# A change to a kernel

A Trainium2 kernel in Tile for eight cores. Each change is traced through the code before it is run; then its result is given, and at the end why.

## The inputs

From the reference program:

~~~python
kernel_name = 'mk_seq_preln_d1_jaxref_r4_1d669d'
~~~

The reference program's inputs, by name, type and shape, before any split over the cores:

~~~text
L0_attn_x: bfloat16 [8, 1024, 256]
L0_attn_ln_g: bfloat16 [256]
L0_attn_ln_b: bfloat16 [256]
L0_attn_W_in: bfloat16 [256, 1024]
L0_attn_conv_w: bfloat16 [512, 1, 4]
L0_attn_conv_b: bfloat16 [512]
L0_attn_W_xproj: bfloat16 [512, 96]
L0_attn_W_dt: bfloat16 [64, 512]
L0_attn_b_dt: bfloat16 [512]
L0_attn_A_log: bfloat16 [512, 16]
L0_attn_D_param: bfloat16 [512]
L0_attn_W_out: bfloat16 [512, 256]
L0_ffn_Wg: bfloat16 [256, 8]
L0_ffn_bg: bfloat16 [8]
L0_ffn_W1: bfloat16 [8, 256, 512]
L0_ffn_b1: bfloat16 [8, 512]
L0_ffn_W2: bfloat16 [8, 512, 256]
L0_ffn_b2: bfloat16 [8, 256]
L0_ffn_gamma: bfloat16 [256]
L0_ffn_beta: bfloat16 [256]
~~~

## The kernel

This version passes the check below.

~~~python
import contextlib
from concourse import mybir
from concourse.masks import make_identity
F = mybir.ActivationFunctionType
A = mybir.AluOpType
BF = mybir.dt.bfloat16
F32 = mybir.dt.float32
ET = mybir.EngineType
TCS = [256, 256, 256, 128, 128]
NCH = len(TCS)
OFF = [sum(TCS[:i]) for i in range(NCH)]
NTS = [t // 128 for t in TCS]
SPU = [512 // t for t in TCS]
UPK = [16 // k for k in SPU]
NUS = [4 * k for k in UPK]
QUICK = [False, False, True, True, True]
GU = [sum(NUS[:i]) for i in range(NCH + 1)]
NST = 16
SEQ = 1024
EPS = 1e-5
def input_shard_spec():
    return {"L0_attn_x": (("core_a", "core_b", "hbm"), None, None)}
def kernel(tc, ins, outs):
    nc = tc.nc
    V, S, P, T = nc.vector, nc.scalar, nc.gpsimd, nc.tensor
    out = outs[0]
    p = {k.replace("L0_", ""): v for k, v in ins.items()}
    x = p["attn_x"]
    events = []
    def at(t, f, *a):
        events.append((t, len(events), f, a))
    with contextlib.ExitStack() as es:
        cst = es.enter_context(tc.sbuf_pool(name="cst", bufs=1))
        sb = es.enter_context(tc.sbuf_pool(name="sb", bufs=2))
        ps = es.enter_context(tc.psum_pool(name="ps", bufs=1))
        def mm():
            return ps.tile([128, 512], F32, name="mm", tag="mm", bufs=3)
        xt = cst.tile([128, 8, 256], BF, name="xt")
        xv = x[0, :, :].rearrange("(b q) d -> q b d", q=128)
        Win = cst.tile([128, 2, 1024], BF, name="Win")
        winv = p["attn_W_in"][:, :].rearrange("(k q) n -> q k n", q=128)
        rows = cst.tile([16, 128], BF, name="rows")
        cwr = sb.tile([1, 2048], BF, name="cwr", tag="dg", bufs=4)
        nk = cst.tile([128, 512], BF, name="nk")
        V.memset(nk[:], -1.0 / 256)
        nc.sync.dma_start(out=xt[:, 0:2, :], in_=xv[:, 0:2, :])
        nc.scalar.dma_start(out=Win[:, :, 0:512], in_=winv[:, :, 0:512])
        nc.sync.dma_start(out=cwr[:], in_=p["attn_conv_w"][:, :, :].rearrange("a b c -> b (a c)"))
        r0 = 0
        rowidx = {}
        for nm, ap, eng in (("g", p["attn_ln_g"], nc.sync), ("b", p["attn_ln_b"], nc.sync), ("cb", p["attn_conv_b"], nc.scalar), ("bdt", p["attn_b_dt"], nc.sync), ("D", p["attn_D_param"], nc.sync)):
            k = ap.shape[0] // 128
            eng.dma_start(out=rows[r0:r0 + k, :], in_=ap[:].rearrange("(k q) -> k q", q=128))
            rowidx[nm] = r0
            r0 += k
        nc.scalar.dma_start(out=Win[:, :, 512:], in_=winv[:, :, 512:])
        Alog = cst.tile([128, 4, NST], BF, name="Alog")
        nc.gpsimd.dma_start(out=Alog[:], in_=p["attn_A_log"][:, :].rearrange("(k q) n -> q k n", q=128))
        Wxp = cst.tile([128, 4, 96], BF, name="Wxp")
        nc.sync.dma_start(out=Wxp[:], in_=p["attn_W_xproj"][:, :].rearrange("(k q) n -> q k n", q=128))
        Wdt = cst.tile([64, 512], BF, name="Wdt")
        nc.sync.dma_start(out=Wdt[:], in_=p["attn_W_dt"][:, :])
        nc.sync.dma_start(out=xt[:, 2:8, :], in_=xv[:, 2:8, :])
        I = cst.tile([128, 128], BF, name="I")
        I2 = cst.tile([128, 128, 2], BF, name="I2")
        ones = cst.tile([1, 128], BF, name="ones")
        mhalf = cst.tile([128, 16], F32, name="mhalf")
        zz = cst.tile([128, 8], F32, name="zz")
        sel = cst.tile([8, 8, 128], BF, name="sel")
        sel1 = cst.tile([8, 8, 128], BF, name="sel1")
        vec = cst.tile([128, 16], F32, name="vec")
        cws = sb.tile([128, 4, 512], BF, name="cws", tag="Cb", bufs=4)
        dD = cst.tile([128, 4, 128], BF, name="dD")
        Wc = [cst.tile([128, 2, 512], BF, name=f"Wc{k}") for k in range(4)]
        u = cst.tile([128, 4, SEQ], BF, name="u")
        z = cst.tile([128, 4, SEQ], BF, name="z")
        dl = cst.tile([128, 4, SEQ], BF, name="dl")
        hT = cst.tile([128, 2, 4 + SEQ], BF, name="hT")
        xr = cst.tile([128, 8, 256], BF, name="xr")
        h = cst.tile([128, 8, 256], BF, name="h")
        Bt = cst.tile([128, 8, 16], BF, name="Bt")
        Aneg = cst.tile([128, 4, NST], F32, name="Aneg")
        bs = cst.tile([128, 8, 6], F32, name="bs")
        mv = cst.tile([128, 8, 2], F32, name="mv")
        q = cst.tile([128, 2, 8], F32, name="q")
        qk = cst.tile([128, 4, 8], F32, name="qk")
        cdram = nc.dram_tensor("cdram", [NST, SEQ], BF)
        st = [dict() for _ in range(NCH)]
        W = {}
        def col(nm, i):
            return vec[:, rowidx[nm] + i:rowidx[nm] + i + 1]
        def consts0():
            V.memset(mhalf[:], -0.5)
            V.memset(zz[:], 0.0)
            V.memset(ones[:], 1.0)
            V.memset(hT[:, :, 0:4], 0.0)
            make_identity(nc, I[:])
        at(-5.0, consts0)
        def warm(n):
            pt = ps.tile([128, 512], F32, name="acc", tag="acc", bufs=1)
            for i in range(n):
                T.matmul(pt[:], lhsT=nk[:, 0:128], rhs=nk[:], start=True, stop=True)
        def vecs():
            pr = mm()
            T.matmul(pr[:, 0:16], lhsT=rows[:, :], rhs=I[:16, :16], start=True, stop=True)
            V.tensor_copy(vec[:], pr[:, 0:16])
        def cwp(k):
            pt = mm()
            T.matmul(pt[:], lhsT=ones[:], rhs=cwr[:].rearrange("o (c k) -> o k c", k=4)[:, k, :], start=True, stop=True)
            S.activation(cws[:, k, :], pt[:], F.Copy)
        def wcmul(i):
            k, kt = i // 2, i % 2
            (P if i in (3, 5) else V).tensor_tensor(Wc[k][:, kt, :], Win[:, kt, 0:512], cws[:, k, :], A.mult)
        def late_loads(after):
            def ld(name, shape, src):
                t = cst.tile(shape, BF, name=name)
                i = nc.sync.dma_start(out=t[:], in_=src)
                tc.add_manual_dep(i.ins, after.ins.name, mybir.DependencyInfo(mybir.DependencyClass.Sync, mybir.DependencyReason.DATA), reason="late load")
                W[name] = t
            ld("b1", [8, 512], p["ffn_b1"][:, :])
            ld("Wout", [128, 4, 256], p["attn_W_out"][:, :].rearrange("(k q) n -> q k n", q=128))
            ld("Wg", [128, 2, 8], p["ffn_Wg"][:, :].rearrange("(k q) n -> q k n", q=128))
            ld("b2", [8, 256], p["ffn_b2"][:, :])
            ld("gam", [128, 256], p["ffn_gamma"][:].rearrange("(a d) -> a d", a=1).broadcast_to([128, 256]))
            ld("bet", [128, 256], p["ffn_beta"][:].rearrange("(a d) -> a d", a=1).broadcast_to([128, 256]))
            ld("bg", [1, 8], p["ffn_bg"][:].rearrange("(a d) -> a d", a=1))
            ld("W1", [128, 8, 2, 512], p["ffn_W1"][:, :, :].rearrange("e (k q) f -> q e k f", q=128))
            ld("W2", [128, 8, 4, 256], p["ffn_W2"][:, :, :].rearrange("e (k q) f -> q e k f", q=128))
        def lateconst():
            V.tensor_copy(I2[:], I[:].rearrange("q (t o) -> q t o", o=1).broadcast_to([128, 128, 2]))
            P.tensor_scalar(sel[:], I[0:8, 0:8].rearrange("q (e o) -> q e o", o=1).broadcast_to([8, 8, 128]), 1.0 / 256, None, A.mult)
            P.tensor_copy(sel1[:], I[0:8, 0:8].rearrange("q (e o) -> q e o", o=1).broadcast_to([8, 8, 128]))
            for k in range(4):
                P.tensor_scalar(dD[:, k, :], I[:], col("D", k), None, A.mult)
        def w1fold(e):
            pt = mm()
            T.matmul(pt[:], lhsT=nk[:, 0:128], rhs=W["W1"][:, e, 0, :], start=True, stop=False)
            T.matmul(pt[:], lhsT=nk[:, 0:128], rhs=W["W1"][:, e, 1, :], start=False, stop=False)
            T.matmul(pt[:], lhsT=sel[:, e, :], rhs=W["b1"][:, :], start=False, stop=True)
            vb = sb.tile([128, 512], BF, name="vb", bufs=2)
            S.activation(vb[:], pt[:], F.Copy)
            return vb
        def w1fold2(e, cell):
            nc.gpsimd.dma_start(out=W["W1"][:, e, :, :], in_=cell[e][:].rearrange("q (o f) -> q o f", o=1).broadcast_to([128, 2, 512]), accum_op=A.add)
        def pstat(lo, hi):
            for b in range(lo, hi):
                V.bn_stats(bs[:, b, :], xt[:, b, :])
            for b in range(lo, hi):
                V.bn_aggr(mv[:, b, :], bs[:, b, :])
            V.tensor_scalar(q[:, 0, lo:hi], mv[:, lo:hi, 1], 1.0 + EPS, EPS * EPS, A.mult, A.add)
            P.tensor_tensor(q[:, 0, lo:hi], q[:, 0, lo:hi], mhalf[:, :hi - lo], A.pow)
        def pq1(lo, hi):
            V.tensor_scalar(q[:, 1, lo:hi], mv[:, lo:hi, 1], EPS, None, A.add)
            P.tensor_tensor(q[:, 1, lo:hi], q[:, 1, lo:hi], mhalf[:, :hi - lo], A.pow)
        def ph(lo, hi):
            V.scalar_tensor_tensor(qk[:, 0, lo:hi], mv[:, lo:hi, 0], -1.0, q[:, 0, lo:hi], A.mult, A.mult)
            for b in range(lo, hi):
                i = V.tensor_scalar(h[:, b, :], xt[:, b, :], q[:, 0, b:b + 1], qk[:, 0, b:b + 1], A.mult, A.add)
            return i
        def pxr(lo, hi):
            V.tensor_scalar(qk[:, 1, lo:hi], q[:, 1, lo:hi], 1.0, None, A.add)
            V.scalar_tensor_tensor(qk[:, 2, lo:hi], mv[:, lo:hi, 0], -1.0, q[:, 1, lo:hi], A.mult, A.mult)
            for b in range(lo, hi):
                V.tensor_scalar(xr[:, b, :], xt[:, b, :], qk[:, 1, b:b + 1], qk[:, 2, b:b + 1], A.mult, A.add)
        def phT(c, cell):
            pt = mm()
            for k in range(2):
                for b in range(2):
                    T.matmul(pt[:, k * 256 + b * 128:k * 256 + (b + 1) * 128], lhsT=h[:, 2 * c + b, k * 128:(k + 1) * 128], rhs=I[:], start=True, stop=True)
            cell["hT", c] = pt
        def phT2(c, cell):
            for k in range(2):
                V.tensor_scalar(hT[:, k, 4 + c * 256:260 + c * 256], cell["hT", c][:, k * 256:(k + 1) * 256], col("g", k), col("b", k), A.mult, A.add)
        def pu(c, kp, cell):
            pt = mm()
            t0 = c * 256
            for kk in range(2):
                k = 2 * kp + kk
                i = 0
                for tap in range(4):
                    for kt in range(2):
                        T.matmul(pt[:, kk * 256:(kk + 1) * 256], lhsT=Wc[tap][:, kt, k * 128:(k + 1) * 128], rhs=hT[:, kt, 1 + tap + t0:257 + tap + t0], start=i == 0, stop=i == 7)
                        i += 1
            cell["u", c, kp] = pt
        def pu2(c, kp, cell, func):
            for kk in range(2):
                k = 2 * kp + kk
                S.activation(u[:, k, c * 256:(c + 1) * 256], cell["u", c, kp][:, kk * 256:(kk + 1) * 256], func, bias=col("cb", k))
        def pz(c, kp, cell):
            pt = mm()
            for kk in range(2):
                k = 2 * kp + kk
                for kt in range(2):
                    T.matmul(pt[:, kk * 256:(kk + 1) * 256], lhsT=Win[:, kt, 512 + k * 128:512 + (k + 1) * 128], rhs=hT[:, kt, 4 + c * 256:260 + c * 256], start=kt == 0, stop=kt == 1)
            cell["z", c, kp] = pt
        def pz2(c, kp, cell, func):
            S.activation(z[:, 2 * kp:2 * kp + 2, c * 256:(c + 1) * 256], cell["z", c, kp][:].rearrange("q (k t) -> q k t", k=2), func)
        def pdbc(c, cell):
            ts = slice(c * 256, (c + 1) * 256)
            pt = mm()
            for k in range(4):
                T.matmul(pt[:96, :256], lhsT=Wxp[:, k, :], rhs=u[:, k, ts], start=k == 0, stop=k == 3)
            pb = mm()
            for b in range(2):
                for k in range(4):
                    T.matmul(pb[:, b * 16:(b + 1) * 16], lhsT=u[:, k, c * 256 + b * 128:c * 256 + (b + 1) * 128], rhs=Wxp[:, k, 64:80], start=k == 0, stop=k == 3)
            cell["dbc", c], cell["pB", c] = pt, pb
        def pdbc2(c, cell):
            ts = slice(c * 256, (c + 1) * 256)
            dbc = sb.tile([96, 256], BF, name="dbc")
            V.tensor_copy(dbc[:], cell["dbc", c][:96, :256])
            V.tensor_copy(Bt[:, 2 * c:2 * c + 2, :], cell["pB", c][:, :32].rearrange("q (b n) -> q b n", n=16))
            cell["dbcs", c] = dbc
            nc.sync.dma_start(out=cdram[:, ts], in_=dbc[80:96, :])
        def pdt(c, kp, cell):
            pt = mm()
            for kk in range(2):
                k = 2 * kp + kk
                T.matmul(pt[:, kk * 256:(kk + 1) * 256], lhsT=Wdt[:, k * 128:(k + 1) * 128], rhs=cell["dbcs", c][0:64, :], start=True, stop=True)
            cell["dt", c, kp] = pt
        def pdt2(c, kp, cell, func):
            for kk in range(2):
                k = 2 * kp + kk
                S.activation(dl[:, k, c * 256:(c + 1) * 256], cell["dt", c, kp][:, kk * 256:(kk + 1) * 256], func, bias=col("bdt", k))
        def aneg():
            S.activation(Aneg[:], Alog[:], F.Exp)
        def aneg2():
            V.tensor_scalar(Aneg[:], Aneg[:], -1.0, None, A.mult)
        def q0(c):
            d = st[c]
            o, n = OFF[c], TCS[c]
            d["du"] = sb.tile([128, 4, 256], BF, name="du", bufs=1)
            d["duT"] = sb.tile([128, 2, 512], BF, name="duT")
            V.tensor_tensor(d["du"][:, :, :n], dl[:, :, o:o + n], u[:, :, o:o + n], A.mult)
        def qT(c, b):
            d = st[c]
            pt = mm()
            for k in range(4):
                T.matmul(pt[:, k * 128:(k + 1) * 128], lhsT=d["du"][:, k, b * 128:(b + 1) * 128], rhs=I[:], start=True, stop=True)
            d["pT", b] = pt
        def qT2(c, b):
            if c == 0 and b == 0:
                V.tensor_copy(st[c]["duT"][:, b, :], st[c]["pT", b][:])
            else:
                S.activation(st[c]["duT"][:, b, :], st[c]["pT", b][:], F.Copy)
        def qg(c, b, lo=0, hi=8):
            if lo == 0:
                st[c].setdefault("dg", {})[b] = sb.tile([128, 8, 128, 2], BF, name="dg", tag="dg", bufs=4)
            V.tensor_tensor(
                st[c]["dg"][b][:, lo:hi], I2[:].rearrange("q t (o l) -> q o t l", o=1).broadcast_to([128, hi - lo, 128, 2]),
                Bt[:, OFF[c] // 128 + b, 2 * lo:2 * hi].rearrange("q (h o l) -> q h o l", o=1, l=2).broadcast_to([128, hi - lo, 128, 2]), A.mult)
        def qa0(c):
            a0 = sb.tile([128, 4, NST], F32, name="a0")
            V.tensor_tensor(a0[:], Aneg[:], dl[:, :, OFF[c]:OFF[c] + 1].broadcast_to([128, 4, NST]), A.mult)
            st[c]["a0"] = a0
        def qa1(c):
            S.activation(st[c]["a0"][:], st[c]["a0"][:], F.Exp)
        def qC(c):
            n = TCS[c]
            w = 2048 // n
            st[c]["Cb"] = []
            for j in range(16 // w):
                t = sb.tile([128, 2048], BF, name="Cb", tag="Cb", bufs=4)
                nc.sync.dma_start(out=t[:].rearrange("q (n t) -> q n t", t=n), in_=cdram[w * j:w * j + w, OFF[c]:OFF[c] + n].rearrange("(a n) t -> a n t", a=1).broadcast_to([128, w, n]))
                st[c]["Cb"].append(t)
        NR = 12
        def un(c, i):
            return i // UPK[c], SPU[c] * (i % UPK[c])
        def sbegin(c):
            d = st[c]
            d["carry"] = sb.tile([128, 4, NST], BF, name="carry")
            d["yz"] = sb.tile([128, 4, 256], BF, name="yz")
            if c == 0:
                pairs = [cst.tile([128, 1024], BF, name=f"rg{i}") for i in range(NR // 2)]
                W["ring"] = [pairs[i // 2][:, i % 2 * 512:i % 2 * 512 + 512] for i in range(NR)]
                for t in pairs:
                    V.memset(t[:].rearrange("q (n t) -> q n t", n=4)[:, :, 0:1], 0.0)
                fl = [xt[:].rearrange("q b d -> q (b d)")[:, i * 1024:(i + 1) * 1024] for i in range(2)]
                fl += [w[:].rearrange("q k c -> q (k c)") for w in Wc] + [Win[:, i, :] for i in range(2)] + [hT[:, i, 0:1024] for i in range(2)]
                W["a34"] = fl + [t[:] for t in pairs]
        def sexp(c, i):
            k, n0 = un(c, i)
            n = TCS[c]
            if c == 3:
                a = W["a34"][i]
                for j in range(4):
                    S.activation(a.rearrange("q (h s t) -> q h s t", h=2, t=128)[:, :, j, 1:], dl[:, k, OFF[c]:OFF[c] + 256].rearrange("q (h t) -> q h t", t=128)[:, :, 1:], F.Exp, scale=Aneg[:, k, n0 + j:n0 + j + 1])
                S.activation(a.rearrange("q (s t) -> q s t", t=128)[:, :, 0:1], zz[:].rearrange("q (n o) -> q n o", o=1), F.Copy)
                return
            a = W["ring"][(GU[c] + i) % NR].rearrange("q (n t) -> q n t", t=n)
            for j in range(SPU[c]):
                S.activation(a[:, j, 1:], dl[:, k, OFF[c] + 1:OFF[c] + n], F.Exp, scale=Aneg[:, k, n0 + j:n0 + j + 1])
        def scorr(c, k):
            st[c]["corr", k] = sb.tile([128, NST], BF, name="corr")
            P.tensor_tensor(st[c]["corr", k][:], st[c]["a0"][:, k, :], st[c - 1]["carry"][:, k, :], A.mult)
        def sm(c, i):
            d = st[c]
            k, n0 = un(c, i)
            m = ps.tile([128, 512], F32, name="m", tag="m", bufs=3)
            ops = []
            for j in range(SPU[c]):
                for b in range(NTS[c]):
                    n = n0 + j
                    ops.append((j * TCS[c] + b * 128, 128, d["duT"][:, b, k * 128:(k + 1) * 128], d["dg"][b][:, n // 2, :, n % 2]))
                if c > 0:
                    ops.append((j * TCS[c], 1, I[:], d["corr", k][:, n0 + j:n0 + j + 1]))
            for jj, (o, wd, lt, rh) in enumerate(ops):
                T.matmul(m[:, o:o + wd], lhsT=lt, rhs=rh, start=jj == 0, stop=jj == len(ops) - 1, skip_group_check=True)
            d["m", i] = m
        def sscan(c, i):
            d = st[c]
            if i % 4 == 0:
                d["s", i // 4] = sb.tile([128, 4, 512], BF, name="s", bufs=3)
            if c < 3:
                V.tensor_tensor_scan(d["s", i // 4][:, i % 4, :], W["ring"][(GU[c] + i) % NR], d["m", i][:], 0.0, A.mult, A.add)
            else:
                V.tensor_tensor_scan(d["s", i // 4][:, i % 4, :], W["a34"][i][:, (c - 3) * 512:(c - 2) * 512], d["m", i][:], 0.0, A.mult, A.add)
        def sr(c, i):
            d = st[c]
            k, n0 = un(c, i)
            n = TCS[c]
            r = sb.tile([128, 512], BF, name="r", bufs=6)
            eng = V if (i % 8 == 5 and c == 0) or (c == NCH - 1 and i in (11, 13, 15)) else P
            o = n0 * n % 2048
            eng.tensor_tensor(r[:], d["s", i // 4][:, i % 4, :], d["Cb"][n0 * n // 2048][:, o:o + 512], A.mult)
            d["r", i] = r
            if i % 4 == 3 and c + 1 < NCH:
                lo = SPU[c] * (i // 4 * 4 % UPK[c])
                P.tensor_copy(d["carry"][:, k, lo:lo + 4 * SPU[c]], d["s", i // 4][:].rearrange("q a (n t) -> q (a n) t", t=n)[:, :, n - 1])
        def sy(c, i):
            d = st[c]
            k, n0 = un(c, i)
            n, g = TCS[c], SPU[c]
            if i % 16 == 0:
                d["y"] = ps.tile([128, 512], F32, name="y", tag="y", bufs=1)
                for e in range(g):
                    T.matmul(d["y"][:, e * n:(e + 1) * n], lhsT=dD[:, k + e, :], rhs=u[:, k + e, OFF[c]:OFF[c] + n], start=e == 0, stop=False, skip_group_check=True)
            for j in range(g):
                T.matmul(d["y"][:, (k % g) * n:(k % g + 1) * n], lhsT=I[:], rhs=d["r", i][:, j * n:(j + 1) * n], start=False, stop=i % 16 == 15 and j == g - 1, skip_group_check=True)
        def syz(c, kp):
            d = st[c]
            n, g = TCS[c], SPU[c]
            V.tensor_tensor(d["yz"][:, g * kp:g * kp + g, :n], d["y"][:].rearrange("q (k t) -> q k t", k=g), z[:, g * kp:g * kp + g, OFF[c]:OFF[c] + n], A.mult)
        def ln_stats(c, src):
            d = st[c]
            NT, n = NTS[c], TCS[c]
            b_ = sb.tile([128, 2, 6], F32, name="bst2")
            m_ = sb.tile([128, 2, 2], F32, name="mv2")
            d["lq"] = sb.tile([128, 2, 2], F32, name="lq")
            d["lm"] = m_
            for b in range(NT):
                V.bn_stats(b_[:, b, :], src(b))
            for b in range(NT):
                V.bn_aggr(m_[:, b, :], b_[:, b, :])
            V.tensor_scalar(d["lq"][:, 0, :NT], m_[:, :NT, 1], EPS, None, A.add)
            P.tensor_tensor(d["lq"][:, 0, :NT], d["lq"][:, 0, :NT], mhalf[:, :NT], A.pow)
        def ln_nb(c):
            d = st[c]
            NT, n = NTS[c], TCS[c]
            V.scalar_tensor_tensor(d["lq"][:, 1, :NT], d["lm"][:, :NT, 0], -1.0, d["lq"][:, 0, :NT], A.mult, A.mult)
        def m1(c):
            d = st[c]
            NT, n = NTS[c], TCS[c]
            pt = mm()
            for b in range(NT):
                o = pt[:, b * 256:(b + 1) * 256]
                for k in range(4):
                    T.matmul(o, lhsT=d["yz"][:, k, b * 128:(b + 1) * 128], rhs=W["Wout"][:, k, :], start=k == 0, stop=False)
                T.matmul(o, lhsT=I[:], rhs=xr[:, OFF[c] // 128 + b, :], start=False, stop=True)
            d["p1"] = pt
        def m1b(c):
            d = st[c]
            NT, n = NTS[c], TCS[c]
            d["x2"] = sb.tile([128, 2, 256], F32, name="x2", bufs=1)
            S.activation(d["x2"][:].rearrange("q b d -> q (b d)")[:, :NT * 256], d["p1"][:, :NT * 256], F.Copy)
        def m2(c):
            d = st[c]
            NT, n = NTS[c], TCS[c]
            d["xf"] = sb.tile([128, 2, 256], BF, name="xf")
            d["x2b"] = sb.tile([128, 2, 256], BF, name="x2b")
            for b in range(NT):
                if c < NCH - 1:
                    S.activation(d["xf"][:, b, :], d["x2"][:, b, :], F.Identity, scale=d["lq"][:, 0, b:b + 1], bias=d["lq"][:, 1, b:b + 1])
                else:
                    V.tensor_scalar(d["xf"][:, b, :], d["x2"][:, b, :], d["lq"][:, 0, b:b + 1], d["lq"][:, 1, b:b + 1], A.mult, A.add)
            P.tensor_tensor(d["x2b"][:, :NT], d["x2"][:, :NT], W["bet"][:].rearrange("q (o d) -> q o d", o=1).broadcast_to([128, NT, 256]), A.add)
        def m3(c):
            d = st[c]
            NT, n = NTS[c], TCS[c]
            pt = mm()
            for k in range(2):
                for b in range(NT):
                    T.matmul(pt[:, k * n + b * 128:k * n + (b + 1) * 128], lhsT=d["xf"][:, b, k * 128:(k + 1) * 128], rhs=I[:], start=True, stop=True)
            d["p3"] = pt
        def m3b(c):
            d = st[c]
            NT, n = NTS[c], TCS[c]
            d["xfT"] = sb.tile([128, 2, 256], BF, name="xfT")[:, :, :n]
            d["xfp"] = sb.tile([128, 2, 256], BF, name="xfp")[:, :, :n]
            if c < NCH - 1:
                S.activation(d["xfT"], d["p3"][:, :2 * n].rearrange("q (k t) -> q k t", k=2), F.Copy)
            else:
                V.tensor_copy(d["xfT"], d["p3"][:, :2 * n].rearrange("q (k t) -> q k t", k=2))
            S.activation(d["xfp"], d["p3"][:, :2 * n].rearrange("q (k t) -> q k t", k=2), F.Copy, bias=1.0)
        def m4(c):
            d = st[c]
            NT, n = NTS[c], TCS[c]
            pt = mm()
            for b in range(NT):
                for k in range(2):
                    T.matmul(pt[:, b * 8:b * 8 + 8], lhsT=d["xfT"][:, k, b * 128:(b + 1) * 128], rhs=W["Wg"][:, k, :], start=k == 0, stop=False)
                T.matmul(pt[:, b * 8:b * 8 + 8], lhsT=ones[:], rhs=W["bg"][:], start=False, stop=True)
            d["p4"] = pt
        def m4b(c):
            d = st[c]
            NT, n = NTS[c], TCS[c]
            nt = NT
            lg = sb.tile([128, 2, 8], F32, name="lg")[:, :nt]
            top = sb.tile([128, 2, 8], F32, name="top")[:, :nt]
            d["lg"], d["top"] = lg, top
            d["ex"] = sb.tile([128, 2, 8], F32, name="ex")[:, :nt]
            V.tensor_copy(lg, d["p4"][:, :nt * 8].rearrange("q (b e) -> q b e", e=8))
            for b in range(nt):
                V.max(top[:, b, :], lg[:, b, :])
            V.tensor_tensor(d["ex"], lg, top[:, :, 0:1].broadcast_to([128, nt, 8]), A.subtract)
        def m4e(c):
            d = st[c]
            S.activation(d["ex"], d["ex"], F.Exp)
        def m4c(c):
            d = st[c]
            NT, n = NTS[c], TCS[c]
            nt = NT
            w = sb.tile([128, 2, 8], F32, name="w")[:, :nt]
            sm_ = sb.tile([128, 2, 1], F32, name="sm")[:, :nt]
            d["wb"] = sb.tile([128, 2, 8], BF, name="wb")[:, :nt]
            V.tensor_tensor(w, d["lg"], d["top"][:, :, 1:2].broadcast_to([128, nt, 8]), A.is_ge)
            V.tensor_tensor(w, w, d["ex"], A.mult)
            V.reduce_sum(sm_, w, axis=mybir.AxisListType.X)
            V.reciprocal(sm_, sm_[:])
            V.tensor_tensor(d["wb"], w, sm_.broadcast_to([128, nt, 8]), A.mult)
        def m5(c):
            d = st[c]
            NT, n = NTS[c], TCS[c]
            pw = mm()
            for b in range(NT):
                T.matmul(pw[:8, b * 128:(b + 1) * 128], lhsT=d["wb"][:, b, :], rhs=I[:], start=True, stop=True)
            d["pw"] = pw
        def m5b(c):
            d = st[c]
            NT, n = NTS[c], TCS[c]
            d["wT"] = sb.tile([8, 256], BF, name="wT")[:, :n]
            V.tensor_copy(d["wT"], d["pw"][:8, :n])
            if not QUICK[c]:
                dr = nc.dram_tensor(f"wdram{c}", [8, n], BF)
                nc.sync.dma_start(out=dr[:, :], in_=d["wT"])
                d["wB"] = sb.tile([128, 8, 256], BF, name="wB", bufs=1)[:, :, :n]
                nc.sync.dma_start(out=d["wB"], in_=dr[:, :].rearrange("(o e) t -> o e t", o=1).broadcast_to([128, 8, n]))
        def m6(c):
            d = st[c]
            NT, n = NTS[c], TCS[c]
            tag = "acc" if c < NCH - 1 else "y"
            d["acc"] = ps.tile([128, 512], F32, name=tag, tag=tag, bufs=1)
            for b in range(NT):
                o = d["acc"][:, b * 256:(b + 1) * 256]
                T.matmul(o, lhsT=d["wT"][:, b * 128:(b + 1) * 128], rhs=W["b2"][:], start=b == 0, stop=False, skip_group_check=True)
                T.matmul(o, lhsT=I[:], rhs=d["xf"][:, b, :], start=False, stop=False, skip_group_check=True)
        def wsel(c, e):
            n, g = TCS[c], SPU[c]
            pt = mm()
            for j in range(g):
                T.matmul(pt[:, j * n:(j + 1) * n], lhsT=sel1[:, e + j, :], rhs=st[c]["wT"], start=True, stop=True)
                st[c]["ws", e + j] = pt[:, j * n:(j + 1) * n]
        def mxe(c, e):
            d = st[c]
            n = TCS[c]
            xe = sb.tile([128, 2, 256], BF, name="xe", bufs=3)
            src = d["ws", e] if QUICK[c] else d["wB"][:, e, :]
            V.tensor_tensor(xe[:, :, :n], d["xfp"], src.rearrange("q (a t) -> q a t", a=1).broadcast_to([128, 2, n]), A.mult)
            d["xe", e] = xe
        def mw1(c, e, fp):
            d = st[c]
            n, g = TCS[c], SPU[c]
            pt = mm() if c < NCH - 1 or e % 2 else ps.tile([128, 512], F32, name="m", tag="m", bufs=3)
            for ff in range(g):
                fi = g * fp + ff
                for kt in range(2):
                    T.matmul(pt[:, ff * n:(ff + 1) * n], lhsT=W["W1"][:, e, kt, fi * 128:(fi + 1) * 128], rhs=d["xe", e][:, kt, :n], start=kt == 0, stop=kt == 1)
            d["ph", e, fp] = pt
        def mrelu(c, e, fp):
            d = st[c]
            hh = sb.tile([128, 512], BF, name="hh", bufs=4)
            if (c == NCH - 1 and e % 2):
                V.tensor_scalar(hh[:], d["ph", e, fp][:], 0.0, None, A.max)
            else:
                S.activation(hh[:], d["ph", e, fp][:], F.Relu)
            d["hh", e, fp] = hh
        def mw2(c, e, fp):
            d = st[c]
            n, g = TCS[c], SPU[c]
            last = e == 7 and fp == 4 // g - 1
            for b in range(NTS[c]):
                for ff in range(g):
                    T.matmul(d["acc"][:, b * 256:(b + 1) * 256], lhsT=d["hh", e, fp][:, ff * n + b * 128:ff * n + (b + 1) * 128], rhs=W["W2"][:, e, g * fp + ff, :], start=False, stop=last and b == NTS[c] - 1 and ff == g - 1, skip_group_check=True)
        def m9(c):
            d = st[c]
            NT, n = NTS[c], TCS[c]
            o = sb.tile([128, 2, 256], BF, name="o")
            d["o"] = o
            for b in range(NT):
                if c < NCH - 1:
                    S.activation(o[:, b, :], d["acc"][:, b * 256:(b + 1) * 256], F.Identity, scale=d["lq"][:, 0, b:b + 1], bias=d["lq"][:, 1, b:b + 1])
                else:
                    V.tensor_scalar(o[:, b, :], d["acc"][:, b * 256:(b + 1) * 256], d["lq"][:, 0, b:b + 1], d["lq"][:, 1, b:b + 1], A.mult, A.add)
        def m10(c):
            d = st[c]
            NT, n = NTS[c], TCS[c]
            o = d["o"]
            E = P if c < NCH - 1 else V
            E.tensor_tensor(o[:, :NT], o[:, :NT], W["gam"][:].rearrange("q (o d) -> q o d", o=1).broadcast_to([128, NT, 256]), A.mult)
            E.tensor_tensor(o[:, :NT], o[:, :NT], d["x2b"][:, :NT], A.add)
        def gather(c):
            d = st[c]
            NT, n = NTS[c], TCS[c]
            ev = sb.tile([128, 4096], BF, name="ev", bufs=1)[:, :8 * NT * 256].rearrange("q (r f) -> q r f", r=8)
            with tc.collective(replica_groups=[list(range(8))], shared_outs=[ev], sems=1) as cc:
                (recv,) = cc.sems
                cc.remote_dma_broadcast_einops(ev, d["o"][:].rearrange("q b d -> q (b d)")[:, :NT * 256], remote_sem=recv, repeat="R p f -> S p R f")
                cc.wait_inc(recv, 16, acquire=[ev])
            for b in range(NT):
                for hf in range(2 if c == NCH - 1 else 1):
                    w = 8 if c < NCH - 1 else 4
                    (nc.scalar if hf else nc.sync).dma_start(
                        out=out[hf * w:hf * w + w, OFF[c] + b * 128:OFF[c] + (b + 1) * 128, :].rearrange("r q d -> q r d"), in_=ev[:, hf * w:hf * w + w, b * 256:(b + 1) * 256])
        cell = {}
        at(-4.9, warm, 8)
        for k in range(4):
            at(-4.8 + .01 * k, cwp, k)
        at(-4.7, aneg)
        at(-4.6, pstat, 0, 2)
        def phf():
            late_loads(ph(0, 2))
        at(-4.5, phf)
        at(-4.4, vecs)
        at(-4.3, phT, 0, cell)
        at(-4.25, warm, 7)
        at(-3.84, aneg2)
        for i in range(8):
            at(-4.2 + 0.01 * i + (.2 if i > 3 else 0), wcmul, i)
        at(-4.1, phT2, 0, cell)
        at(-3.85, lateconst)
        for kp in range(2):
            at(-3.8 + .2 * kp, pu, 0, kp, cell)
            at(-3.7 + .2 * kp, pu2, 0, kp, cell, F.Silu)
        at(-3.2, pdbc, 0, cell)
        at(-3.15, pdbc2, 0, cell)
        for kp in range(2):
            at(-3.1 + .1 * kp, pdt, 0, kp, cell)
            at(-3.05 + .1 * kp, pdt2, 0, kp, cell, F.Softplus)
        at(-2.9, qC, 0)
        at(-2.8, qg, 0, 0, 0, 8)
        at(-2.8, qg, 0, 1, 0, 3)
        at(-2.7, q0, 0)
        at(0.05, qg, 0, 1, 3, 8)
        for b in range(2):
            at(-2.2 + .02 * b, qT, 0, b)
            at(-2.15 + .02 * b, qT2, 0, b)
        at(-2.1, sbegin, 0)
        U = 1.5
        TT = [U * GU[c] for c in range(NCH + 1)]
        L = U * 32
        for c in range(NCH):
            T0 = TT[c]
            if c > 0:
                at(T0 - 16 * U, sbegin, c)
                for k in range(4):
                    at(T0 + U * (UPK[c] * k - 3.2), scorr, c, k)
            for i in range(NUS[c]):
                t = T0 + U * i
                if c < 4:
                    at(max(t - U * (NR - 1.6), -2.0) if c < 3 else T0 + U * (1.3 * i - 12), sexp, c, i)
                at(max(t - U * 2, -1.9), sm, c, i)
                at(t, sscan, c, i)
                at(t + 0.3, sr, c, i)
                lag = U * (3.2 if c < NCH - 1 else max(1.8, 3.3 - .15 * i))
                at(t + lag + (1.7 if i == 16 else 0.21 if i == 17 else 0), sy, c, i)
                if i % 16 == 15:
                    at(t + lag + (2.4 if i == 15 and c < 3 else 1.4), syz, c, i // 16)
        def timeP(c, t):
            at(t, phT, c, cell)
            at(t + 1.2, phT2, c, cell)
            for kp in range(2):
                at(t + 2.6 + 2.4 * kp, pu, c, kp, cell)
                at(t + 8.0 + .01 * kp, pu2, c, kp, cell, F.Silu)
                at(t + 7.2 + 1.4 * kp, pz, c, kp, cell)
                at(t + 8.8 + .2 * kp, pz2, c, kp, cell, F.Silu)
            at(t + 12.3, pdbc, c, cell)
            at(t + 14.5, pdbc2, c, cell)
            for kp in range(2):
                at(t + 15.7 + .5 * kp, pdt, c, kp, cell)
                at(t + 17.5 + .01 * kp, pdt2, c, kp, cell, F.Softplus)
        def timeQ(c, tC):
            at(tC, qC, c)
            T0 = TT[c]
            at(T0 - 12, q0, c)
            for b in range(NTS[c]):
                at(T0 - 10.5 + .3 * b, qT, c, b)
                at(T0 - 9 + .3 * b, qT2, c, b)
                at(T0 - 11 + 3.2 * b, qg, c, b)
            at(T0 - 10.0, qa0, c)
            at(T0 - 8.0, qa1, c)
        def z0():
            for kp in range(2):
                pz2(0, kp, cell, F.Silu)
        at(0.1, pstat, 2, 4)
        at(1.6, ph, 2, 4)
        timeP(1, 3.0)
        for kp in range(2):
            at(3.0 + 8.7 + .2 * kp, pz, 0, kp, cell)
            at(3.0 + 9.1 + .2 * kp, pz2, 0, kp, cell, F.Silu)
        at(12.1, pstat, 4, 8)
        at(14.0, ph, 4, 8)
        timeP(2, 24.0)
        timeQ(1, 20.0)
        timeQ(2, TT[1] + 10)
        timeQ(3, TT[2] + 20)
        timeQ(4, TT[3] + 2)
        at(30.0, pq1, 0, 8)
        for b in range(8):
            at(33.0 + U * b, (lambda b=b: pxr(b, b + 1)))
        timeP(3, 2 * L + 1.0)
        for e in range(8):
            t = 22 + 6.5 * e
            def wf(e=e):
                cell[e] = w1fold(e)
            at(t, wf)
            at(t + 2.0, w1fold2, e, cell)
        def timeM(c, t, dte, span):
            last = c == NCH - 1
            at(t, m1, c)
            if last:
                at(t + .5, lambda: ln_stats(c, lambda b: st[c]["p1"][:, b * 256:(b + 1) * 256]))
                hops = (.8, 1.8, 2.0, 2.5, 3.0, 3.4, 4.2, 4.5, 5.0, 5.5, 6.0, 6.5)
            else:
                at(t + 3.3, lambda: ln_stats(c, lambda b: st[c]["x2"][:, b, :]))
                hops = (1.3, 6.3, 7.2, 8.8, 10.0, 11.5, 13.7, 14.6, 17.0, 18.0, 20.0, dte - 1.9)
                if QUICK[c]:
                    hops = tuple(.8 * v for v in hops[:-1]) + hops[-1:]
            for dt, f in zip(hops, (m1b, ln_nb, m2, m3, m3b, m4, m4b, m4e, m4c, m5, m5b, m6)):
                at(t + dt, f, c)
            te = t + dte
            x, y = (1.2, 1.7) if last else (2.0, 2.4)
            nf = 4 // SPU[c]
            for e in range(8):
                s = te + span * e
                if QUICK[c] and e % SPU[c] == 0:
                    at(s - x - .2, wsel, c, e)
                at(s - x, mxe, c, e)
                for fp in range(nf):
                    at(s + fp * span / nf, mw1, c, e, fp)
                    at(s + fp * span / nf + .7, mrelu, c, e, fp)
                    at(s + fp * span / nf + y, mw2, c, e, fp)
            tf = te + 7 * span + (nf - 1) * span / nf + y + (.6 if last else 2.0)
            at(tf, lambda: ln_stats(c, lambda b: st[c]["acc"][:, b * 256:(b + 1) * 256]))
            at(tf + (.5 if last else 2.5), ln_nb, c)
            at(tf + (.6 if last else 3.2), m9, c)
            at(tf + (.7 if last else 5.0), m10, c)
            print("MoE", c, round(t, 1), round(te, 1), round(tf, 1), [round(v, 1) for v in TT])
            return tf + (1 if last else 7)
        for c in range(NCH):
            tM = TT[c + 1] - U + U * (3.2 if c < NCH - 1 else 1.8) + 1.4 + (.6 if c == NCH - 1 else 1.2)
            te = timeM(c, tM, [27.5, 27.5, 18.5, 19.1, 8.0][c], [3.7, 3.2, 2.0, 1.0, 1.1][c])
            at(te, gather, c)
        events.sort(key=lambda e: e[:2])
        with tc.manual_schedule(engines={ET.Activation, ET.DVE, ET.PE, ET.Pool}):
            for _, _, f, a in events:
                f(*a)
~~~

## The check

Each version is built for the chip and then run in the instruction-level simulator with its race detector on. The run must end, and the outputs must be finite and agree with the reference within bounds. A version can fail by a data race, a semaphore race, a deadlock, NaN or inf, wrong values, a read of memory that it has not written, or a refusal by the build. The simulator fills memory that was never written with NaN and refuses most reads of bytes that still belong to an earlier tile. Tile gives a tile its slot at its first write; tiles of one tag take their slots in the order in which the code first writes them, while other ready work may be reordered; a deadlock over slots is found when the kernel is built.

## Change 1, to the kernel above

~~~diff
--- before.py
+++ after.py
@@ -577,7 +577,7 @@
             for i in range(NUS[c]):
                 t = T0 + U * i
                 if c < 4:
-                    at(max(t - U * (NR - 1.6), -2.0) if c < 3 else T0 + U * (1.3 * i - 12), sexp, c, i)
+                    at(max(t - U * (NR - 1.6), -2.0) if c < 3 else T0 + U * (1.25 * i - 9), sexp, c, i)
                 at(max(t - U * 2, -1.9), sm, c, i)
                 at(t, sscan, c, i)
                 at(t + 0.3, sr, c, i)
@@ -627,9 +627,9 @@
         at(30.0, pq1, 0, 8)
         for b in range(8):
             at(33.0 + U * b, (lambda b=b: pxr(b, b + 1)))
-        timeP(3, 2 * L + 1.0)
+        timeP(3, L + 1.0)
         for e in range(8):
-            t = 22 + 6.5 * e
+            t = (14.5, 21, 36, 41, 46.5, 59.5, 64.2, 69)[e]
             def wf(e=e):
                 cell[e] = w1fold(e)
             at(t, wf)
~~~

### Trace

1. Hunk one: the event time of `sexp` for c == 3 goes from `T0 + U * (1.3 * i - 12)` to `T0 + U * (1.25 * i - 9)`. It touches the `a34` buffers (`xt`, `Wc`, `Win`, `hT`, ring pairs). Hunk two: `timeP(3, ...)` starts at `L + 1.0` instead of `2 * L + 1.0`. It touches `hT`, `u`, `z`, `dl`, `Bt`, `cdram` for chunk 3, tag `dbc`, and PSUM tag `mm` (3 slots). Hunk three: the `w1fold` times become 14.5, 21, 36, 41, 46.5, 59.5, 64.2, 69. It touches `mm`, `vb` (2 slots) and `W1`.

2. Constants: GU = 0, 32, 64, 96, 112, 128; TT = 0, 48, 96, 144, 168, 192; L = 48. The event list is sorted, so these times decide program order on four engines.

3. Hunk one, producer before reader. `sexp(3,i)` is at 130.5 + 1.875i and `sscan(3,i)` at 144 + 1.5i: i=0 gives 130.5 and 144, i=8 gives 145.5 and 156, i=15 gives 158.6 and 166.5. Every write is traced before its scan. The c=4 scans start at 168, after all of them.

4. Do the later writes hit live ring slots? `a34[10+j]` is pair j, slots 2j and 2j+1. Their last c=2 use is at i=21+2j, scanned at 127.5+3j: j=0 at 127.5, j=5 at 142.5. The new writes are at 149.25 (j=0) to 158.6 (j=5). The scans precede them, so this closes.

5. `a34[0..9]` lie over `xt`, `Wc`, `Win` and `hT`. Last reads: `pxr` of `xt` at 43.5; with hunk two, `pu(3,1)` at 54.0 and `pz(3,1)` at 57.6. First overwrite is 130.5. This margin grew.

6. Hunk two, inputs. `phT(3)` at 49 reads `h[:, 6:8]`, written by `at(14.0, ph, 4, 8)`. `phT2` at 50.2 writes `hT` columns 772 to 1027; `pu` at 51.6 follows, and its three leading columns come from chunk 2 at 25.2. `u`, `z`, `dl` and `Bt` take chunk-3 ranges that no earlier phase uses. The `cdram` store at 63.5 precedes `qC(3)` at 116. The third and fourth `dbc` tiles wait on chunks 0 and 1, whose `pdt` reads are long past.

7. Hunk two, slots: can `mm` lock up beside MoE 0, which starts at 53.9? Order (read time in brackets): `w1fold(4)` 46.5 [46.5], `phT` 49 [50.2], `pu0` 51.6 [57.0], `m1` 53.9 [55.2], `pu1` 54.0 [57.01], `pz0` 56.2 [57.8], `pz1` 57.6 [58.0], `w1fold(5)` 59.5 [59.5], `pdbc` pair 61.3 [63.5], `m3` 62.7 [63.9], `w1fold(6)` 64.2, `pdt` 64.7 and 65.2 [66.5], `m4` 65.4 [67.6], `w1fold(7)` 69, `m5` 71.9.

8. Each tile needs one of the three slots free. One case to check: `pz0` at 56.2 may wait while `pu0` is held, whose reader `pu2` is traced at 57.0. Does ScalarE, before that reader, need PE work behind `pz0`? Between the two stands `sexp(1,16)` at 56.4, reusing the slot of `sscan(1,4)` at 54, fed by `sm(1,4)` at 51. `m1b` at 55.2 needs `m1` at 53.9. All of that PE work is ahead of `pz0`, so the wait ends. `pz1` needs `pu0`, `w1fold(5)` needs `pu1`, `m3` needs `w1fold(5)`, `pdt1` needs `m3`, `m4` needs `w1fold(6)`: all read earlier.

9. Hunk three, the earlier folds. `w1fold(0)` at 14.5 follows `pz(1,1)`, `pz(0,0)`, `pz(0,1)`; it needs the first, read at 12.0. `w1fold(1)` at 21 needs a `pdbc` tile, read at 17.5. Around 36: `w1fold(2)`, the `pdbc(2)` pair at 36.3, `qT(1,0)` 37.5, `qT(1,1)` 37.8. The last needs the first `pdbc` tile, copied at 38.5 on VectorE; the VectorE work ahead of it, such as `sscan(0,25)` at 37.5, needs `sm` at 34.5. No cycle. `w1fold(3)` at 41 needs `qT(1,0)`'s successor, read by 39.3; `w1fold(4)` can take the slot of `w1fold(3)`, read at 41.

10. `w1fold(0)` needs `sel` (lateconst, -3.85), `b1` and `W1`, loaded by DMAs named at -4.5 that depend only on `ph(0, 2)`. PE may stall for the load, but nothing in that load needs later PE work.

11. `w1fold2` runs 2.0 after each fold: the last at 71, while the first `mw1` is at 53.9+27.5 = 81.4. So accumulates precede their readers in program order and follow the fold's own reads. A `vb` slot returns after the DMA two folds back, issued already in every case (e=6 at 64.2 needs e=4 at 48.5). The Trainium skill's DMA page warns of accumulates beside other accesses of the same bytes; each e has its own slice, and Tile orders load, accumulate and read.

12. Removing chunk 3's tiles from 98 to 113 only makes the third-previous `mm` tile older there. No operand, shape or space changes.

13. Forecast: the change only reorders, and no inversion leads to a cycle. The riskiest place is `pz0` of chunk 3, traced before `pu0` is read by `at(t + 8.0 + .01 * kp, pu2, ...)`, whose predecessors need only earlier PE work. A pass is expected.

Verdict before the run: it passes the check (chance of passing: 88 in 100).

### Result

The version passed the check.

## Why change 1 passed

A near version deadlocked:

~~~text
concourse.bass_interp.DeadlockException: Deadlock detected!
Tile mm_1209 (needed by I-1210, InstMatmult from kernel.py::137) is waiting for a slot of tag 'mm' (without tag= or offset=, a tile's tag is its name) of pool 'ps' (bufs=3); all of that tag's slots are held by mm_1130, mm_1168, mm_1188.
If the tiles on a line above must be live at the same time, raise bufs= for their tag or give some of them another tag.
Core 0, ins I-1211, InstMatmult from kernel.py::138 deadlocked waiting for instruction I-1210, InstMatmult from kernel.py::137 to start in instruction I-1211
[cut]
~~~

From that version to this one:

~~~diff
--- before.py
+++ after.py
@@ -630,5 +630,5 @@
         timeP(3, L + 1.0)
         for e in range(8):
-            t = 22 + 6.5 * e
+            t = (14.5, 21, 36, 41, 46.5, 59.5, 64.2, 69)[e]
             def wf(e=e):
                 cell[e] = w1fold(e)
~~~

The riskiest place is a W1 fold falling between chunk 3's `pu` and the `pu2` that empties it. `mm` has three slots, so each tile needs one of them free. A fold is special: `w1fold` issues its matmuls and `S.activation(vb[:], pt[:], F.Copy)` in one event, under `tc.manual_schedule` over PE and Activation.

The near version had `t = 22 + 6.5 * e` with `timeP(3, L + 1.0)`, so fold 5 came at 54.5. The tiles before it were `pu(3,0)` at 51.6, `m1(0)` at 53.9 and `pu(3,1)` at 54.0: mm_1130, mm_1168 and mm_1188 of the message, since counting tiles and instructions together in event order gives the same gaps of 38, 20 and 21 up to mm_1209. That tile is the fold's: lines 137 and 138 of the printed kernel are the first two matmuls of `w1fold`. The fold's matmul waited for any one of these three slots, freed only by `m1b` at 55.2 and `pu2` at 57.0 and 57.01, all on ScalarE. All of these stand behind the fold's own copy, which waits for the matmul: a cycle.

The new tuple puts fold 5 at 59.5. It needs the slot of `pu(3,1)`, read at 57.01, ahead of its copy. `pz(3,0)` at 56.2 can take the slot of `m1(0)`, read by `m1b` at 55.2, and its own reader follows at 57.8, after `pu2`. In the first kernel `timeP(3, 2 * L + 1.0)` kept chunk 3's tiles at 97 and later, away from fold 5. The rule of slots comes from the message and the code.

On a chip. No chip run of this version is shown, and a pass in the simulator leaves that open.

The trace in hindsight. Steps 7 and 8 decided it: with fold 5 at 59.5 they give it `pu1`'s slot, read earlier, and they follow `pz0` past `pu2` to its end. They do not spell out that a fold's copy shares ScalarE's order with `pu2`, which is what the near version broke.

Step 12 is false in a number: "from 98 to 113". The old `timeP(3, 2 * L + 1.0)` starts at 97, where `phT` takes its `mm` tile, and its last is `pdt` at 113.2; the conclusion is untouched. The other event times recount correctly.

The result settles that the inversion at `qT(1,1)` (37.8 against 38.5) does not deadlock.

To carry over. When events of a hand-ordered schedule are moved, list the tiles of a small-slot tag in order and check, for each, that the reader freeing its slot does not stand behind that tile's own reader on the same engine; here, each W1 fold against `pu` and `pu2`.
